# A change to a kernel

A Trainium2 kernel in Tile for eight cores. Each change is traced through the code before it is run; then its result is given, and at the end why.

## The reference

~~~python
import numpy as np
import jax
import jax.numpy as jnp
def _softmax(x, axis=-1):
    return jax.nn.softmax(x, axis=axis)
def _gelu(x):
    return jax.nn.gelu(x, approximate=True)
def _silu(x):
    return jax.nn.silu(x)
def _sigmoid(x):
    return jax.nn.sigmoid(x)
def _layernorm(x, axis=-1, eps=1e-05):
    m = jnp.mean(x, axis=axis, keepdims=True)
    v = jnp.var(x, axis=axis, keepdims=True)
    return (x - m) / jnp.sqrt(v + eps)
def _scatter_add(tgt, idx, src, axis=0):
    return tgt.at[idx].add(src)
def _segment_sum(src, seg, n):
    return jax.ops.segment_sum(src, seg, n)
kernel_name = 'mk_adaln_d1_jaxref_r8_0b6c38'
def setup_float32(seed: int=0):
    np.random.seed(seed)
    _w = jnp.asarray
    def _L0_attn_setup():
        import jax, jax.numpy as jnp
        import numpy as np
        import math
        D_MODEL = 256
        N_HEADS = 16
        D_HEAD = 128
        BATCH = 2
        SEQ = 256
        key = jax.random.key(0)
        ks = jax.random.split(key, 5)
        std = 0.02
        x = jax.random.normal(ks[0], (BATCH, SEQ, D_MODEL), dtype=jnp.float32)
        W_Q = std * jax.random.normal(ks[1], (N_HEADS, D_HEAD, D_MODEL), dtype=jnp.float32)
        W_K = std * jax.random.normal(ks[2], (N_HEADS, D_HEAD, D_MODEL), dtype=jnp.float32)
        W_V = std * jax.random.normal(ks[3], (N_HEADS, D_HEAD, D_MODEL), dtype=jnp.float32)
        W_O = std * jax.random.normal(ks[4], (N_HEADS, D_MODEL, D_HEAD), dtype=jnp.float32)
        return {'x': x, 'W_Q': W_Q, 'W_K': W_K, 'W_V': W_V, 'W_O': W_O}
    _L0_attn_in = _L0_attn_setup()
    def _L0_ffn_setup():
        import jax, jax.numpy as jnp
        import numpy as np
        B, S, D = (4, 256, 256)
        E = 8
        N_SHARE = 2
        N_ROUTED = E - N_SHARE
        H = 1024 // E
        key = jax.random.key(0)
        ks = jax.random.split(key, 12)
        s = 0.02
        return {'x': jax.random.normal(ks[0], (B, S, D), jnp.float32), 'Wg': jax.random.normal(ks[1], (D, E), jnp.float32) * s, 'bg': jnp.zeros((E,), jnp.float32), 'Wgate': jax.random.normal(ks[2], (N_ROUTED, D, H), jnp.float32) * s, 'bgate': jnp.zeros((N_ROUTED, H), jnp.float32), 'Wup': jax.random.normal(ks[3], (N_ROUTED, D, H), jnp.float32) * s, 'bup': jnp.zeros((N_ROUTED, H), jnp.float32), 'Wdown': jax.random.normal(ks[4], (N_ROUTED, H, D), jnp.float32) * s, 'bdown': jnp.zeros((N_ROUTED, D), jnp.float32), 'Ws_up': jax.random.normal(ks[5], (D, N_SHARE * H), jnp.float32) * s, 'bs_up': jnp.zeros((N_SHARE * H,), jnp.float32), 'Ws_down': jax.random.normal(ks[6], (N_SHARE * H, D), jnp.float32) * s, 'bs_down': jnp.zeros((D,), jnp.float32)}
    _L0_ffn_in = _L0_ffn_setup()
    _L0_c = _w((lambda *s: np.random.randn(*s).astype(np.float32) * 0.05)(8, 256))
    _L0_wmod = _w((lambda *s: np.random.randn(*s).astype(np.float32) * 0.05)(256, 6 * 256) * 256 ** (-0.5))
    _d = {'L0_attn_x': _L0_attn_in['x'], 'L0_attn_W_Q': _L0_attn_in['W_Q'], 'L0_attn_W_K': _L0_attn_in['W_K'], 'L0_attn_W_V': _L0_attn_in['W_V'], 'L0_attn_W_O': _L0_attn_in['W_O'], 'L0_ffn_Wg': _L0_ffn_in['Wg'], 'L0_ffn_bg': _L0_ffn_in['bg'], 'L0_ffn_Wgate': _L0_ffn_in['Wgate'], 'L0_ffn_bgate': _L0_ffn_in['bgate'], 'L0_ffn_Wup': _L0_ffn_in['Wup'], 'L0_ffn_bup': _L0_ffn_in['bup'], 'L0_ffn_Wdown': _L0_ffn_in['Wdown'], 'L0_ffn_bdown': _L0_ffn_in['bdown'], 'L0_ffn_Ws_up': _L0_ffn_in['Ws_up'], 'L0_ffn_bs_up': _L0_ffn_in['bs_up'], 'L0_ffn_Ws_down': _L0_ffn_in['Ws_down'], 'L0_ffn_bs_down': _L0_ffn_in['bs_down'], 'L0_c': _L0_c, 'L0_wmod': _L0_wmod}
    _x0 = _d['L0_attn_x']
    _d['L0_attn_x'] = jax.random.normal(jax.random.fold_in(jax.random.key(0), 1), (8, 512, 256), dtype=_x0.dtype)
    del _x0
    return _d
def reference_float32(L0_attn_x, L0_attn_W_Q, L0_attn_W_K, L0_attn_W_V, L0_attn_W_O, L0_ffn_Wg, L0_ffn_bg, L0_ffn_Wgate, L0_ffn_bgate, L0_ffn_Wup, L0_ffn_bup, L0_ffn_Wdown, L0_ffn_bdown, L0_ffn_Ws_up, L0_ffn_bs_up, L0_ffn_Ws_down, L0_ffn_bs_down, L0_c, L0_wmod):
    def _L0_attn_ref(x, W_Q, W_K, W_V, W_O):
        import jax, jax.numpy as jnp
        import numpy as np
        import math
        D_MODEL = 256
        N_HEADS = 16
        D_HEAD = 128
        BATCH = 2
        SEQ = 256
        d_head = W_Q.shape[1]
        seq_len = x.shape[1]
        scale = 1.0 / math.sqrt(d_head)
        q = jnp.einsum('bsd,hed->bhse', x, W_Q)
        k = jnp.einsum('bsd,hed->bhse', x, W_K)
        v = jnp.einsum('bsd,hed->bhse', x, W_V)
        scores = jnp.einsum('bhse,bhme->bhsm', q, k) * scale
        causal = jnp.triu(jnp.ones((seq_len, seq_len), dtype=bool), k=1)
        scores = jnp.where(causal, jnp.float32(-1000000000.0), scores)
        pattern = jax.nn.softmax(scores, axis=-1)
        z = jnp.einsum('bhsm,bhme->bhse', pattern, v)
        out = jnp.einsum('bhse,hde->bsd', z, W_O)
        return out
    def _L0_ffn_ref(x, Wg, bg, Wgate, bgate, Wup, bup, Wdown, bdown, Ws_up, bs_up, Ws_down, bs_down):
        import jax, jax.numpy as jnp
        import numpy as np
        B, S, D = (4, 256, 256)
        E = 8
        N_SHARE = 2
        N_ROUTED = E - N_SHARE
        H = 1024 // E
        b, s, d = x.shape
        T = b * s
        n = Wgate.shape[0]
        xf = x.reshape(T, d)
        gate = xf @ Wg + bg
        vals, ids = jax.lax.top_k(gate, n)
        rows = jnp.arange(T)[:, None]
        masked = jnp.full_like(gate, -jnp.inf).at[rows, ids].set(vals)
        probs = jax.nn.softmax(masked, axis=-1)
        routed_mask = (ids[:, :, None] == jnp.arange(n)).any(axis=1)
        w = probs[:, :n] * routed_mask
        g = jnp.einsum('td,ndh->tnh', xf, Wgate) + bgate
        u = jnp.einsum('td,ndh->tnh', xf, Wup) + bup
        h = jax.nn.silu(g) * u
        eo = jnp.einsum('tnh,nhd->tnd', h, Wdown) + bdown
        routed_out = jnp.einsum('tnd,tn->td', eo, w)
        share = jax.nn.silu(xf @ Ws_up + bs_up) @ Ws_down + bs_down
        return (routed_out + share).reshape(b, s, d)
    x = L0_attn_x
    mod = (_silu(L0_c) @ L0_wmod).reshape(L0_c.shape[0], 6, 1, -1)
    sa, ca, ga, sb, cb, gb = (mod[:, 0], mod[:, 1], mod[:, 2], mod[:, 3], mod[:, 4], mod[:, 5])
    ga = (2 * (ga >= 0) - 1) * jnp.maximum(jnp.abs(ga), 0.25)
    gb = (2 * (gb >= 0) - 1) * jnp.maximum(jnp.abs(gb), 0.25)
    h = _layernorm(x, axis=-1) * (1 + ca) + sa
    x = x + ga * _L0_attn_ref(h, L0_attn_W_Q, L0_attn_W_K, L0_attn_W_V, L0_attn_W_O)
    h = _layernorm(x, axis=-1) * (1 + cb) + sb
    x = x + gb * _L0_ffn_ref(h, L0_ffn_Wg, L0_ffn_bg, L0_ffn_Wgate, L0_ffn_bgate, L0_ffn_Wup, L0_ffn_bup, L0_ffn_Wdown, L0_ffn_bdown, L0_ffn_Ws_up, L0_ffn_bs_up, L0_ffn_Ws_down, L0_ffn_bs_down)
    return x
_drawn_inputs = setup_float32
def setup_float32(seed=0):
    import zlib
    import numpy as np
    out = dict(_drawn_inputs(seed))
    spreads = {'L0_ffn_bg': (0.0, 0.8),
     'L0_ffn_bgate': (0.0, 0.8),
     'L0_ffn_bup': (0.0, 0.8),
     'L0_ffn_bdown': (0.0, 0.8),
     'L0_ffn_bs_up': (0.0, 0.8),
     'L0_ffn_bs_down': (0.0, 1.076)}
    factors = {'L0_attn_W_Q': 8.0,
     'L0_attn_W_K': 8.0,
     'L0_attn_W_V': 6.8,
     'L0_attn_W_O': 6.717,
     'L0_ffn_Wg': 8.0,
     'L0_ffn_Wgate': 8.0,
     'L0_ffn_Wup': 8.0,
     'L0_ffn_Wdown': 8.0,
     'L0_ffn_Ws_up': 4.298,
     'L0_ffn_Ws_down': 4.051}
    for name, (base, spread) in spreads.items():
        noise = np.random.default_rng([zlib.crc32(name.encode()), seed]).standard_normal(out[name].shape)
        drawn = base * np.exp(spread * noise) if base else spread * noise
        out[name] = jnp.asarray(drawn.astype(out[name].dtype))
    for name, factor in factors.items():
        out[name] = (out[name] * factor).astype(out[name].dtype)
    return out
def setup_inputs():
    return {k: jnp.asarray(v).astype(jnp.bfloat16) for k, v in setup_float32(0).items()}
def reference(**inputs):
    out = reference_float32(**{k: v.astype(jnp.float32) for k, v in inputs.items()})
    return jax.tree.map(lambda v: v.astype(jnp.bfloat16), out)
~~~

## The kernel

This version passes the check below.

~~~python
import math
import concourse.bass as bass
import concourse.tile as tile
from concourse import mybir
from concourse.libnrt import ArmIdentity, get_dma_mask_from_physical
F32 = mybir.dt.float32
BF = mybir.dt.bfloat16
ACT = mybir.ActivationFunctionType
ALU = mybir.AluOpType
AX = mybir.AxisListType
POOL = mybir.EngineType.Pool
NH, DH, D, S = 16, 128, 256, 512
NT = 4
TS = ((0, 1, 2), (3,))
NE, H = 6, 128
ZD = 10
SCALE = 1.0 / math.sqrt(DH)
EPS = 1e-5
def input_shard_spec():
    b = ("core_a", "core_b", "hbm")
    return {"L0_attn_x": (b, None, None), "L0_c": (b, None)}
def kernel(tc: tile.TileContext, ins: dict, outs: list) -> None:
    nc = tc.nc
    out = outs[0]
    x = ins["L0_attn_x"]
    with (
        tc.sbuf_pool(name="const", bufs=1) as cst,
        tc.sbuf_pool(name="work", bufs=3) as wk,
        tc.psum_pool(name="ps", bufs=8) as ps,
    ):
        xs = cst.tile([128, NT, D], BF, name="xs")
        rtb = cst.tile([128, 14], BF, name="rtb")
        wmod = cst.tile([128, 2, 6 * D], BF, name="wmod")
        WT = cst.tile([128, 3, 2, NH, 128], BF, name="WT")
        WoT = cst.tile([128, NH, D], BF, name="WoT")
        wg = cst.tile([128, 2, 8], BF, name="wg")
        bg = cst.tile([128, 8], BF, name="bg")
        wga = cst.tile([128, 2, NE, H], BF, name="wga")
        wup = cst.tile([128, 2, NE, H], BF, name="wup")
        wsu = cst.tile([128, 2, 2 * H], BF, name="wsu")
        wdn = cst.tile([128, NE + 2, D], BF, name="wdn")
        bdn = cst.tile([128, D], BF, name="bdn")
        xr = x[0].rearrange("(t p) d -> p t d", p=128)
        cT = cst.tile([128, 2], BF, name="cT")
        nc.sync.dma_start(out=xs[:, 0:2, :], in_=xr[:, 0:2, :])
        nc.scalar.dma_start(out=xs[:, 2:4, :], in_=xr[:, 2:4, :])
        nc.sync.dma_start(out=cT[:], in_=ins["L0_c"][0].rearrange("(k p) -> p k", p=128))
        wmr = ins["L0_wmod"].rearrange("(k p) n -> p k n", p=128)
        def load_t(name, a, b):
            w = ins["L0_attn_" + name][a:b].rearrange("h r c -> (h r) c")
            if name == "W_O":
                dst = WoT[:, a:b, :].rearrange("p h d -> p (h d)")[:, None, :]
            else:
                dst = WT[:, ("W_Q", "W_K", "W_V").index(name), :, a:b, :].rearrange("p k h e -> p k (h e)")
            nc.sync.dma_start_transpose(out=dst, in_=w)
        nc.sync.dma_start(out=wmod[:, :, 0:2 * D], in_=wmr[:, :, 0:2 * D])
        for a, b in ((0, 2), (2, 4)):
            for name in ("W_Q", "W_K", "W_V"):
                load_t(name, a, b)
        nc.sync.dma_start(out=wmod[:, :, 2 * D:], in_=wmr[:, :, 2 * D:])
        for a, b in ((4, 8), (8, 16)):
            for name in ("W_Q", "W_K", "W_V"):
                load_t(name, a, b)
        load_t("W_O", 0, 8)
        def load_ffn(i):
            if i == 0:
                nc.sync.dma_start(out=rtb[:, 0:6], in_=ins["L0_ffn_bgate"].rearrange("n p -> p n"))
                nc.sync.dma_start(out=rtb[:, 6:12], in_=ins["L0_ffn_bup"].rearrange("n p -> p n"))
                nc.sync.dma_start(out=rtb[:, 12:14], in_=ins["L0_ffn_bs_up"].rearrange("(n p) -> p n", p=128))
                nc.sync.dma_start(out=bdn[0:6, :], in_=ins["L0_ffn_bdown"][:, :])
                nc.sync.dma_start(out=bdn[6:7, :], in_=ins["L0_ffn_bs_down"][None, :])
            elif i == 1:
                nc.sync.dma_start(out=wdn[:, 0:NE], in_=ins["L0_ffn_Wdown"].rearrange("n p d -> p n d"))
                nc.sync.dma_start(out=wdn[:, NE:], in_=ins["L0_ffn_Ws_down"].rearrange("(n p) d -> p n d", p=128))
            elif i == 2:
                nc.sync.dma_start(out=wg[:], in_=ins["L0_ffn_Wg"].rearrange("(k p) n -> p k n", p=128))
                nc.sync.dma_start(out=bg[0:1, :], in_=ins["L0_ffn_bg"][None, :])
                nc.sync.dma_start(out=wsu[:], in_=ins["L0_ffn_Ws_up"].rearrange("(k p) n -> p k n", p=128))
            else:
                k = i - 3
                for w, name in ((wga, "L0_ffn_Wgate"), (wup, "L0_ffn_Wup")):
                    nc.sync.dma_start(out=w[:, k], in_=ins[name].rearrange("n (k p) h -> k p n h", p=128)[k])
        ident = cst.tile([128, 128], BF, name="ident")
        nc.gpsimd.memset(ident[:], 1.0)
        nc.gpsimd.affine_select(ident[:], ident[:], [[1, 128]], ALU.is_equal, 0.0, base=0, channel_multiplier=-1)
        mhalf = cst.tile([128, NT], F32, name="mhalf")
        nc.gpsimd.memset(mhalf[:], -0.5)
        nc.gpsimd.memset(bdn[:], 0.0)
        nc.gpsimd.memset(bg[:], 0.0)
        ones = cst.tile([128, 128], BF, name="ones")
        nc.vector.memset(ones[:], 1.0)
        shift = cst.tile([128, 1], F32, name="shift")
        nc.vector.memset(shift[:], -18.0)
        V = cst.tile([128, NT, NH, 130], BF, name="V")
        sel = cst.tile([128, NE, 128], BF, name="sel")
        def ln_stats(src, tiles, name, side=lambda i: None):
            n = len(tiles)
            st = wk.tile([128, n, 6], F32, name="st" + name, tag="st")
            mv = wk.tile([128, n, 2], F32, name="mv" + name, tag="mv")
            rs = wk.tile([128, n], F32, name="rs" + name, tag="rs")
            for i, t in enumerate(tiles):
                nc.vector.bn_stats(st[:, i, :], src[:, t, :])
                side(i)
            for i in range(n):
                nc.vector.bn_aggr(mv[:, i, :], st[:, i, :])
            side(n)
            nc.vector.tensor_scalar(rs[:], mv[:, :, 1], EPS, None, ALU.add)
            nc.gpsimd.tensor_tensor(rs[:], rs[:], mhalf[:, 0:n], ALU.pow)
            return mv, rs
        def ln_apply(src, tiles, dst_bf, stats):
            mv, rs = stats
            for i, t in enumerate(tiles):
                nc.vector.tensor_scalar(dst_bf[:, i, :], src[:, t, :], mv[:, i, 0:1], rs[:, i:i + 1],
                                        ALU.subtract, ALU.mult)
        sc_e = cst.tile([128, 2], F32, name="sc_e")
        sc_r = cst.tile([128, 2], F32, name="sc_r")
        sc_f = cst.tile([128, 2], F32, name="sc_f")
        scT = cst.tile([128, 2, 3], BF, name="scT")
        mod = cst.tile([128, 12], F32, name="mod")
        gcol = cst.tile([128, 4], BF, name="gcol")
        grow = cst.tile([1, 2 * D], BF, name="grow")
        gab = cst.tile([128, 2 * D], BF, name="gab")
        gate = gab[:].rearrange("q (p a) -> q a p", a=4)
        rt = cst.tile([128, 14], F32, name="rt")
        def silu_c(i):
            if i == 0:
                nc.vector.tensor_scalar(sc_e[:], sc_e[:], 1.0, None, ALU.add)
            elif i == 1:
                nc.vector.reciprocal(sc_r[:], sc_e[:])
            elif i == 2:
                nc.vector.tensor_tensor(scT[:, :, 0], cT[:], sc_r[:], ALU.mult)
        def mod_h():
            m_ps = ps.tile([128, 4], F32, name="m_psh", tag="b")
            for j in range(4):
                for k in range(2):
                    nc.tensor.matmul(m_ps[:, j:j + 1], wmod[:, k, j * 128:(j + 1) * 128], scT[:, k, 0:1],
                                     start=(k == 0), stop=(k == 1 and j < 2))
                if j >= 2:
                    nc.tensor.matmul(m_ps[:, j:j + 1], ones[0:1, :], ones[0:1, 0:1], start=False, stop=True)
            nc.vector.tensor_copy(mod[:, 0:4], m_ps[:])
        def silu_split():
            nc.vector.tensor_tensor(sc_f[:], cT[:], sc_r[:], ALU.mult)
            for i in range(3):
                if i:
                    nc.vector.tensor_copy(scT[:, :, i], sc_f[:])
                if i < 2:
                    nc.vector.tensor_tensor(sc_f[:], sc_f[:], scT[:, :, i], ALU.subtract)
        def mod_rest():
            m_ps = ps.tile([128, 8, 3], F32, name="m_psr", tag="b")
            for j in range(4, 12):
                for k in range(2):
                    c = (j if j < 6 else j + 4 if j < 8 else j - 2) * 128
                    w = wmod[:, k, c:c + 128]
                    nc.tensor.matmul(m_ps[:, j - 4, :], w, scT[:, k, :], start=(k == 0), stop=(k == 1))
            nc.vector.tensor_reduce(mod[:, 4:12], m_ps[:], AX.X, ALU.add)
            sg = cst.tile([128, 4], F32, name="gsign")
            m = mod[:, 4:8]
            nc.vector.tensor_scalar(sg[:], m, 0.0, 2.0, ALU.is_ge, ALU.mult)
            nc.vector.tensor_scalar(sg[:], sg[:], -1.0, None, ALU.add)
            nc.vector.tensor_tensor(m, m, sg[:], ALU.mult)
            nc.vector.tensor_scalar(m, m, 0.25, None, ALU.max)
            nc.vector.tensor_tensor(m, m, sg[:], ALU.mult)
            nc.vector.tensor_copy(gcol[:], m)
            nc.vector.tensor_scalar(mod[:, 10:12], mod[:, 10:12], 1.0, None, ALU.add)
        def gate_row(i):
            if i == 0:
                nc.gpsimd.dma_start(out=grow[:], in_=gcol[:])
            else:
                nc.gpsimd.dma_start(out=gab[:], in_=grow[:, None, :].broadcast_to([1, 128, 2 * D]))
        def bias_cols():
            nc.vector.tensor_copy(rt[:], rtb[:])
        hn = cst.tile([128, NT, D], BF, name="hn")
        hT = cst.tile([128, 2, S], BF, name="hT")
        wdg = wdn
        bdg = bdn
        tp1 = {}
        def LN1_t(hf):
            for k in range(2):
                tp = tp1[(hf, k)] = ps.tile([128, 256], BF, name=f"tp{k}{hf}", tag="b")
                for i in range(2):
                    nc.tensor.transpose(tp[:, i * 128:(i + 1) * 128], hn[:, hf * 2 + i, k * 128:(k + 1) * 128],
                                        ident[:])
        def LN1_e(hf):
            c = slice(hf * 256, hf * 256 + 256)
            nc.scalar.activation(hT[:, 0, c], tp1[(hf, 0)][:], ACT.Identity, bias=mod[:, 0:1], scale=mod[:, 2:3])
            nc.vector.tensor_scalar(hT[:, 1, c], tp1[(hf, 1)][:], mod[:, 3:4], mod[:, 1:2], ALU.mult, ALU.add)
        QT = cst.tile([128, NH, S], BF, name="QT")
        KT = cst.tile([128, NH, S], BF, name="KT")
        zT = cst.tile([128, NH, S], BF, name="zT")
        def weights_o(h):
            w = WoT[:, h:h + 2, :].rearrange("e h (a p) -> e h a p", a=2)
            nc.gpsimd.tensor_tensor(w, w, gate[:, None, 0:2, :].broadcast_to([128, 2, 2, 128]), ALU.mult)
        pps = {}
        def proj_pe(h, cs):
            for m in range(2):
                if (h, m) not in pps:
                    pps[(h, m)] = ps.tile([128, S], F32, name=f"qk{h}_{m}", tag="b")
                for k in range(2):
                    nc.tensor.matmul(pps[(h, m)][:, cs], WT[:, m, k, h, :], hT[:, k, cs], start=(k == 0), stop=(k == 1))
        def proj_act(h):
            for m, dst in ((0, QT), (1, KT)):
                nc.scalar.activation(dst[:, h, :], pps.pop((h, m))[:], ACT.Copy)
        def proj(h):
            proj_pe(h, slice(0, S))
            proj_act(h)
        def projv(h):
            for t2 in range(2):
                projv_t(h, t2)
        def projv_t(h, t2):
            p_ps = ps.tile([128, 2, 2, 128], F32, name=f"v{h}_{t2}", tag="b")
            for i in range(2):
                t = t2 * 2 + i
                for k in range(2):
                    nc.tensor.matmul(p_ps[:, i], hT[:, k, t * 128:(t + 1) * 128], WT[:, 2, k, h:h + 2, :],
                                     start=(k == 0), stop=(k == 1))
            nc.vector.tensor_copy(V[:, t2 * 2:t2 * 2 + 2, h:h + 2, 0:128], p_ps[:])
        rls = cst.tile([128, NH, NT], F32, name="rls")
        pts = {}
        zs = {}
        def scores(h, half):
            q0, q1 = TS[half][0] * 128, TS[half][-1] * 128 + 128
            for bi, kts in enumerate(((0,), (1, 2)) if half == 0 else ((0, 1, 2, 3),)):
                n = sum(q1 - max(q0, kt * 128) for kt in kts)
                s_ps = ps.tile([128, n], F32, name=f"s{h}_{half}_{bi}", tag="b")
                P = wk.tile([128, n], BF, name=f"p{h}_{half}_{bi}", tag=f"P{n}_{bi}", bufs=4)
                off, dg = 0, []
                for kt in kts:
                    lo = max(q0, kt * 128)
                    w = q1 - lo
                    nc.tensor.matmul(s_ps[:, off:off + w], KT[:, h, kt * 128:(kt + 1) * 128], QT[:, h, lo:lo + w],
                                     start=True, stop=True)
                    for t in range(lo // 128, q1 // 128):
                        pts[(h, kt, t)] = P[:, off + t * 128 - lo:off + t * 128 - lo + 128]
                    if lo == kt * 128:
                        dg.append(off // 128)
                    off += w
                nc.scalar.activation(P[:], s_ps[:], ACT.Exp, bias=shift[:], scale=SCALE)
                d = P[:].rearrange("p (a b) -> p a b", b=128)[:, dg[0]:dg[-1] + 1:max(1, dg[-1] - dg[0]), :]
                nc.gpsimd.affine_select(d, d, [[0, len(dg)], [1, 128]], ALU.is_ge, 0.0, base=0, channel_multiplier=-1)
        def group(h, half):
            if half == 0:
                return [(h, t) for t in TS[0]], rls[:, h, 0:3], zT[:, h, 0:384]
            return [(h, 3), (h + 1, 3)], rls[:, h:h + 2, 3], zT[:, h:h + 2, 384:512]
        pvs = {}
        def pv(h, half):
            pv_pe(h, half)
            pv_dve(h, half)
        def pv_pe(h, half=1):
            items = group(h, half)[0]
            z_ps = pvs[(h, half)] = ps.tile([128, len(items), 130], F32, name=f"z{h}_{half}", tag="b")
            for i, (g, t) in enumerate(items):
                for kt in range(t + 1):
                    nc.tensor.matmul(z_ps[:, i, 0:129], pts.pop((g, kt, t)), V[:, kt, g, 0:129], start=(kt == 0),
                                     stop=(kt == t))
        def pv_dve(h, half=1):
            items, rl, _ = group(h, half)
            n, z_ps = len(items), pvs.pop((h, half))
            nc.vector.reciprocal(rl, z_ps[:, :, 128])
            z = wk.tile([128, n, 128], BF, name=f"zz{h}_{half}", tag=f"zz{half}", bufs=6)
            nc.vector.tensor_tensor(z[:], z_ps[:, :, 0:128], rl[:, :, None].broadcast_to([128, n, 128]), ALU.mult)
            if half == 0:
                nc.sync.dma_start_transpose(out=zT[:, h, 0:384].rearrange("p (a b) -> p a b", b=128),
                                            in_=z[:].rearrange("p a b -> p (a b)"))
            elif h < ZD:
                nc.sync.dma_start_transpose(out=zT[:, h:h + 2, 384:512], in_=z[:].rearrange("p a b -> p (a b)"))
            else:
                zs[(h, half)] = z
        def ztrans(h):
            if h < ZD:
                return
            items, _, dst = group(h, 1)
            t_ps = ps.tile([128, 2, 128], BF, name=f"zt{h}", tag="b")
            z = zs.pop((h, 1))
            for i in range(2):
                nc.tensor.transpose(t_ps[:, i, :], z[:, i, :], ident[:])
            nc.vector.tensor_copy(dst, t_ps[:])
        acc = {}
        def wout(h, half):
            if h == 0:
                for t in TS[half][0::2]:
                    n = min(2, TS[half][-1] + 1 - t)
                    a = ps.tile([128, n, D], F32, name=f"o{t}", tag="b")
                    for i in range(n):
                        acc[t + i] = a[:, i, :], i == 0
            for t in TS[half]:
                a, first = acc[t]
                nc.tensor.matmul(a, zT[:, h, t * 128:(t + 1) * 128], WoT[:, h, :],
                                 start=(h == 0 and first), stop=(h == NH - 1), skip_group_check=True)
            if h == NH - 1:
                for t in TS[half]:
                    nc.vector.tensor_tensor(x2[:, t, :], acc[t][0], xs[:, t, :], ALU.add)
        x2 = cst.tile([128, NT, D], F32, name="x2")
        TN = [len(t) for t in TS]
        ws = [cst.tile([128, TN[i], 8], BF, name=f"w{i}") for i in range(2)]
        for i in range(2):
            nc.vector.memset(ws[i][:], 1.0)
        h2T_ = [cst.tile([128, 2, TN[i] * 128], BF, name=f"h2T{i}") for i in range(2)]
        hid_ = [cst.tile([128, NE + 2, TN[i] * 128], BF, name=f"hid{i}") for i in range(2)]
        wT_ = [cst.tile([128, TN[i] * 128], BF, name=f"wT{i}") for i in range(2)]
        st2 = {}
        rtr = {}
        def ln2_stats(half, side=lambda i: None):
            st2[half] = ln_stats(x2, TS[half], f"2{half}", side)
        def ln2_norm(half):
            hn2 = wk.tile([128, TN[half], D], BF, name=f"hn2_{half}", tag=f"hn2{half}", bufs=1)
            ln_apply(x2, TS[half], hn2, st2[half])
            st2[half] = hn2
        def ln2_a(half):
            ln2_stats(half)
            ln2_norm(half)
        def ln2_b(half):
            hn2, h2T = st2[half], h2T_[half]
            tps = []
            for k in range(2):
                tp = ps.tile([128, TN[half] * 128], BF, name=f"tp2{half}_{k}", tag="b")
                tps.append(tp)
                for i in range(TN[half]):
                    nc.tensor.transpose(tp[:, i * 128:(i + 1) * 128], hn2[:, i, k * 128:(k + 1) * 128], ident[:])
            nc.scalar.activation(h2T[:, 0, :], tps[0][:], ACT.Identity, bias=mod[:, 8:9], scale=mod[:, 10:11])
            nc.vector.tensor_scalar(h2T[:, 1, :], tps[1][:], mod[:, 11:12], mod[:, 9:10], ALU.mult, ALU.add)
        def router_a(half):
            h2T, n = h2T_[half], TN[half]
            gt_ps = ps.tile([128, n, 8], F32, name=f"gt{half}", tag="b")
            for i in range(n):
                for k in range(2):
                    nc.tensor.matmul(gt_ps[:, i, :], h2T[:, k, i * 128:(i + 1) * 128], wg[:, k, :],
                                     start=(k == 0), stop=False)
                nc.tensor.matmul(gt_ps[:, i, :], ones[:], bg[:], start=False, stop=True)
            gl = wk.tile([128, n, 8], F32, name=f"gl{half}", tag=f"gl{half}", bufs=1)
            srt = wk.tile([128, n, 8], F32, name=f"srt{half}", tag=f"srt{half}", bufs=1)
            msk = wk.tile([128, n, 8], F32, name=f"msk{half}", tag=f"msk{half}", bufs=1)
            sm = wk.tile([128, n], F32, name=f"sm{half}", tag=f"sm{half}", bufs=1)
            for i in range(n):
                nc.vector.max(srt[:, i, :], gt_ps[:, i, :])
            nc.vector.tensor_tensor(gl[:], gt_ps[:], srt[:, :, 0:1].broadcast_to([128, n, 8]), ALU.subtract)
            nc.scalar.activation(gl[:], gl[:], ACT.Tanh, scale=0.5)
            nc.vector.tensor_tensor(msk[:], gt_ps[:], srt[:, :, 5:6].broadcast_to([128, n, 8]), ALU.is_ge)
            rtr[half] = gl, msk, sm
        def router_c(half, side=lambda: None):
            gl, msk, sm = rtr[half]
            nc.vector.scalar_tensor_tensor(msk[:], gl[:], 1.0, msk[:], ALU.add, ALU.mult)
            nc.vector.tensor_scalar(gl[:], gl[:], -1.0, 1.0, ALU.mult, ALU.add)
            side()
            nc.vector.reciprocal(gl[:], gl[:])
        def router_d(half):
            for i in range(3):
                router_e(half, i)
        def router_e(half, i):
            gl, msk, sm = rtr[half]
            if i == 0:
                nc.vector.tensor_tensor(gl[:], msk[:], gl[:], ALU.mult)
            if i == 1:
                nc.vector.tensor_reduce(sm[:], gl[:], AX.X, ALU.add)
            if i < 2:
                return
            nc.vector.reciprocal(sm[:], sm[:])
            nc.vector.tensor_tensor(ws[half][:, :, 0:6], gl[:, :, 0:6],
                                    sm[:, :, None].broadcast_to([128, TN[half], 6]), ALU.mult)
        def router_b(half):
            w_ps = ps.tile([8, TN[half] * 128], BF, name=f"wps{half}", tag="b")
            for i in range(TN[half]):
                nc.tensor.transpose(w_ps[:, i * 128:(i + 1) * 128], ws[half][:, i, :], ident[:])
            nc.scalar.activation(wT_[half][0:8, :], w_ps[:], ACT.Copy)
            if half == 0:
                for n in range(NE):
                    (nc.sync if n < NB else nc.gpsimd).dma_start(out=wB[:, n, :], in_=wT_[0][n:n + 1, None, :].broadcast_to([1, 128, 384]))
        y = hn
        NB = 4
        wB = cst.tile([128, NE, 384], BF, name="wB")
        gus = {}
        def gu_pe(half, n, js=(0, 1)):
            h2T, N = h2T_[half], TN[half] * 128
            if (half, n) not in gus:
                if half == 0:
                    gu = [ps.tile([128, N], F32, name=f"gu{half}_{n}_{j}", tag="b")[:] for j in range(2)]
                else:
                    t = ps.tile([128, 2, N], F32, name=f"gu{half}_{n}", tag="b")
                    gu = [t[:, 0], t[:, 1]]
                gus[(half, n)] = [gu, None]
            for j in js:
                for k in range(2):
                    w = (wga, wup)[j][:, k, n, :] if n < NE else wsu[:, k, j * 128:(j + 1) * 128]
                    nc.tensor.matmul(gus[(half, n)][0][j], w, h2T[:, k, :], start=(k == 0), stop=(k == 1))
        def gu_act(half, n):
            hid, e = hid_[half], gus[(half, n)]
            if n < NE:
                if e[1] is None:
                    e[1] = wk.tile([128, TN[half] * 128], BF, name=f"sg{half}_{n}", tag=f"sg{half}" if (half, n) not in ((0, 4), (0, 5)) else f"sgx{n}", bufs=4 if (half, n) not in ((0, 4), (0, 5)) else 1)
                nc.scalar.activation(e[1][:], e[0][0], ACT.Silu, bias=rt[:, n:n + 1])
            else:
                for j in range(2):
                    nc.scalar.activation(hid[:, NE + j, :], e[0][j], ACT.Silu, bias=rt[:, 12 + j:13 + j])
        def gu_mm(half, n):
            gu_pe(half, n)
            gu_act(half, n)
        def gu_dve(half, n):
            if n < NE:
                gu, sg = gus.pop((half, n))
                nc.vector.scalar_tensor_tensor(hid_[half][:, n, :], gu[1], rt[:, 6 + n:7 + n], sg[:], ALU.add, ALU.mult)
        def ffn_gu(half, n):
            gu_mm(half, n)
            gu_dve(half, n)
        def ffn_w(half, n):
            if half == 0:
                h = hid_[0][:, n, :]
                (nc.gpsimd if n < 2 else nc.vector).tensor_tensor(h, h, wB[:, n, :], ALU.mult)
                return
            wb = ps.tile([128, 3, 128], F32, name=f"wb{half}_{n}", tag="b")
            for j in range(3):
                nc.tensor.matmul(wb[:, j], sel[:, n + j, :], wT_[half][:], start=True, stop=True)
            wbs = wk.tile([128, 3, 128], BF, name=f"wbs{half}_{n}", tag="wbs", bufs=3)
            nc.scalar.activation(wbs[:], wb[:], ACT.Copy)
            h = hid_[1][:, n:n + 3, :]
            nc.vector.tensor_tensor(h, h, wbs[:], ALU.mult)
        def ffn_down(half, i, mid=None, at=0):
            hid, wT, t = hid_[half], wT_[half], TS[half][i]
            y_ps = ps.tile([128, D], F32, name=f"y{half}_{i}", tag="b")
            for k, n in enumerate(((0, NE, NE + 1, 4, 5, 2, 1, 3), (NE, NE + 1, 0, 1, 2, 3, 4, 5))[half]):
                nc.tensor.matmul(y_ps[:], hid[:, n, i * 128:(i + 1) * 128], wdg[:, n, :], start=(k == 0), stop=False)
                if mid and k == at:
                    mid()
            nc.tensor.matmul(y_ps[:], wT[:, i * 128:(i + 1) * 128], bdg[:], start=False, stop=True)
            nc.vector.tensor_tensor(y[:, t, :], y_ps[:], x2[:, t, :], ALU.add)
        def own(t):
            nc.scalar.dma_start(out=out[0, t * 128:(t + 1) * 128], in_=y[:, t, :])
        def last_tile(p, what):
            if "s" in what:
                scores(2 * p, 1)
                scores(2 * p + 1, 1)
            if "v" in what:
                pv(2 * p - 2, 1)
            if "z" in what and p >= 2:
                ztrans(2 * p - 4)
            for g in (2 * p - 10, 2 * p - 9) if "o" in what else ():
                wout(g, 1)
        def row_check():
            ok = wk.tile([128, 2, NH * NT], BF, name="ok", tag="ok", bufs=1)
            r = rls[:].rearrange("p a b -> p (a b)")
            nc.gpsimd.tensor_scalar(ok[:, 0], r, 1e-22, None, ALU.is_ge)
            nc.gpsimd.tensor_scalar(ok[:, 1], r, 1e22, None, ALU.is_le)
            return ok
        def row_sum(ok):
            n = wk.tile([128, 1], BF, name="okn", tag="okn", bufs=1)
            with nc.allow_low_precision("an exact integer count, at most 128 a partition"):
                nc.vector.tensor_reduce(n[:], ok[:].rearrange("p a b -> p (a b)"), AX.X, ALU.add)
            return n
        def row_total(n):
            c_ps = ps.tile([1, 1], F32, name="c_ps", tag="b")
            flag = cst.tile([1, 1], mybir.dt.int32, name="flag")
            nc.tensor.matmul(c_ps[:], ones[:, 0:1], n[:], start=True, stop=True)
            nc.vector.tensor_copy(flag[:], c_ps[:])
            return flag
        def safe_attention():
            nc.vector.tensor_copy(x2[:], xs[:])
            fs = ps.tile([128, S], F32, name="fs", tag="b")
            ft = ps.tile([128, S], BF, name="ft", tag="b")
            with tc.For_i(0, NH) as h:
                hs = bass.ds(h, 1)
                for t in range(NT):
                    n = (t + 1) * 128
                    s_ps, t_ps, z_ps, o_ps = fs[:, 0:n], ft[:, 0:n], fs[:, 0:128], fs[:, 128:128 + D]
                    nc.tensor.matmul(s_ps, QT[:, hs, t * 128:n], KT[:, hs, 0:n], start=True, stop=True)
                    sm = wk.tile([128, S], F32, name=f"fsm{t}", tag="fsm", bufs=2)
                    nc.scalar.activation(sm[:, 0:n], s_ps, ACT.Copy, scale=SCALE)
                    nc.gpsimd.affine_select(sm[:, n - 128:n], sm[:, n - 128:n], [[-1, 128]], ALU.is_ge, -1e9, base=0,
                                            channel_multiplier=1)
                    mx = wk.tile([128, 2], F32, name=f"fmx{t}", tag="fmx", bufs=1)
                    nc.vector.tensor_reduce(mx[:, 0:1], sm[:, 0:n], AX.X, ALU.max)
                    nc.vector.tensor_scalar(sm[:, 0:n], sm[:, 0:n], mx[:, 0:1], None, ALU.subtract)
                    nc.scalar.activation(sm[:, 0:n], sm[:, 0:n], ACT.Exp, accum_out=mx[:, 1:2])
                    nc.vector.reciprocal(mx[:, 1:2], mx[:, 1:2])
                    P = wk.tile([128, S], BF, name=f"fp{t}", tag="P512_0", bufs=4)
                    nc.vector.tensor_scalar(P[:, 0:n], sm[:, 0:n], mx[:, 1:2], None, ALU.mult)
                    for kt in range(t + 1):
                        nc.tensor.transpose(t_ps[:, kt * 128:(kt + 1) * 128], P[:, kt * 128:(kt + 1) * 128], ident[:])
                    PT = wk.tile([128, S], BF, name=f"fpt{t}", tag="P512_0", bufs=4)
                    nc.vector.tensor_copy(PT[:, 0:n], t_ps)
                    for kt in range(t + 1):
                        nc.tensor.matmul(z_ps, V[:, kt, hs, 0:128], PT[:, kt * 128:(kt + 1) * 128],
                                         start=(kt == 0), stop=(kt == t))
                    nc.vector.tensor_copy(zT[:, hs, t * 128:n], z_ps)
                    nc.tensor.matmul(o_ps, zT[:, hs, t * 128:n], WoT[:, hs, :], start=True, stop=True)
                    nc.vector.tensor_tensor(x2[:, t, :], x2[:, t, :], o_ps, ALU.add)
        def redo():
            safe_attention()
            for half in range(2):
                ln2_a(half)
                ln2_b(half)
                if half == 0:
                    router_a(0)
                    router_c(0)
                    router_d(0)
                    router_b(0)
                    for n in range(6):
                        gu_pe(0, n)
                        if n < 4:
                            gu_act(0, n)
                        if n < 3:
                            gu_dve(0, n)
        def prep_ffn(n):
            w = (wdn[:, n] if n < NE + 2 else bdn[:]).rearrange("h (a p) -> h a p", a=2)
            nc.gpsimd.tensor_tensor(w, w, gate[:, 2:4, :], ALU.mult)
        gath = cst.tile([128, 7, NT, D], BF, name="gath")
        def warm(name, n, cols=256):
            d_ps = ps.tile([128, cols], F32, name="warm" + name, tag="b")
            for i in range(n):
                nc.tensor.matmul(d_ps[:].rearrange("p (a b) -> p a b", b=128), ones[:],
                                 ones[:, None, :].broadcast_to([128, cols // 128, 128]), start=True, stop=True)
        def at(f, h, *a):
            if 0 <= h < NH:
                f(h, *a)
        nc.gpsimd.memset(V[:, :, 0:2, 128:130], 1.0)
        ALL = {mybir.EngineType.PE, POOL, mybir.EngineType.SP, mybir.EngineType.DVE, mybir.EngineType.Activation}
        with tc.manual_schedule(engines=ALL):
            nc.scalar.activation(sc_e[:], cT[:], ACT.Exp, scale=-1.0)
            sta = ln_stats(xs, (0, 1), "1a", lambda i: silu_c(i - 2))
            silu_c(1)
            stb = ln_stats(xs, (2, 3), "1b", lambda i: silu_c(i + 2))
            warm("a", 18)
            mod_h()
            ln_apply(xs, (0, 1), hn, sta)
            warm("b", 3)
            LN1_t(0)
            ln_apply(xs, (2, 3), hn[:, 2:4, :], stb)
            LN1_e(0)
            warm("c", 1)
            LN1_t(1)
            LN1_e(1)
            proj_pe(0, slice(0, 256))
            projv_t(0, 0)
            nc.gpsimd.memset(V[:, :, 2:NH, 128:130], 1.0)
            silu_split()
        with tc.manual_schedule(engines={mybir.EngineType.PE, POOL, mybir.EngineType.SP}):
            proj_pe(0, slice(256, S))
            proj_act(0)
            projv_t(0, 1)
            proj(1)
            wos = {5: 0, 7: 2, 8: 4, 9: 6, 10: 8, 11: 10, 12: 12, 13: 14}
            wouts = {h: (h - 6,) for h in range(6, 10)} | {10: (4, 5), 11: (6, 7), 12: (8, 9)}
            wouts |= {12: (8,), 13: (9,), 14: (10, 11), 15: (12,)} | {17: (13,), 18: (14,), 19: (15,)}
            for h in range(NH + 4):
                at(scores, h, 0)
                if h % 2 == 1:
                    at(projv, h + 1)
                if h < NH - 1:
                    at(pv, h - 1, 0)
                at(proj, h + 2)
                for g in wouts.get(h, ()) if h != NH - 1 else ():
                    wout(g, 0)
                if h in wos:
                    weights_o(wos[h])
                if h == 1:
                    mod_rest()
                if 2 <= h < 4:
                    gate_row(h - 2)
                if h == 4:
                    load_t("W_O", 8, 16)
                if 5 <= h < 10:
                    load_ffn(h - 5)
                if h == 1:
                    nc.gpsimd.memset(sel[:], 1.0)
                if h == 3 or h == 4:
                    for w in wT_[h - 3:h - 2]:
                        nc.gpsimd.memset(w[:], 0.0)
                if h == 2:
                    nc.gpsimd.affine_select(sel[:], sel[:], [[1, NE], [0, 128]], ALU.is_equal, 0.0, base=0,
                                            channel_multiplier=-1)
                if h >= NH - 1:
                    last_tile(h - NH + 1, "s")
                if h == NH - 1:
                    pv(h - 1, 0)
                    for g in wouts[h]:
                        wout(g, 0)
                if h == NH:
                    pv(NH - 1, 0)
                if h >= NH:
                    last_tile(h - NH + 1, "v" if h == NH else "vz")
                if 9 <= h < 15:
                    prep_ffn(h - 9)
                elif h >= 17:
                    prep_ffn(h - 11)
        with tc.manual_schedule(engines=ALL):
            last_tile(5, "s")
            ln2_stats(0)
            last_tile(5, "vzo")
            last_tile(6, "svzo")
            bias_cols()
            last_tile(7, "s")
            ln2_norm(0)
            last_tile(7, "vzo")
            wout(6, 1)
            pv_pe(14)
            wout(7, 1)
            pv_dve(14)
            ln2_b(0)
            nc.scalar.activation(sc_e[:], h2T_[0][:, 0, 0:2], ACT.Silu)
            ok = row_check()
            for g in range(8, 12):
                wout(g, 1)
            last_tile(8, "z")
            last_tile(9, "z")
            router_a(0)
            gu_pe(0, 0, (0,))
            gu_act(0, 0)
            def rest():
                for g in range(12, 16):
                    wout(g, 1)
                gu_pe(0, 0, (1,))
            oks = row_sum(ok)
            router_c(0, rest)
            ln2_stats(1, lambda i: router_e(0, i))
            router_e(0, 2)
            nc.gpsimd.memset(gath[:, :, 0, 0], 0.0)
            gu_mm(0, 1)
            ln2_norm(1)
            gu_dve(0, 0)
            gu_mm(0, 2)
            flag = row_total(oks)
            router_b(0)
            gu_mm(0, 3)
            gu_dve(0, 1)
            ln2_b(1)
            gu_dve(0, 2)
            gu_mm(0, 4)
            gu_dve(0, 3)
            gu_mm(0, 5)
        total = nc.values_load(flag[0:1, 0:1], min_val=0, max_val=256 * NH * NT,
                               skip_runtime_bounds_check_because="two tests of 128 * NH * NT rows")
        with tc.If(total != 256 * NH * NT, preferred_fallthrough_block=False):
            redo()
        with tc.manual_schedule(engines={mybir.EngineType.PE, POOL, mybir.EngineType.DVE, mybir.EngineType.Activation}):
            gu_pe(1, 0)
            router_a(1)
            gu_act(1, 0)
            ffn_w(0, 0)
            gu_dve(0, 4)
            gu_mm(0, 6)
            ffn_w(0, 1)
            gu_dve(0, 5)
            ffn_w(0, 4)
            ffn_w(0, 5)
            ffn_w(0, 2)
            gu_mm(1, 1)
            ffn_w(0, 3)
            gu_mm(1, 2)
            gu_mm(1, 3)
            router_c(1, lambda: gu_dve(1, 0))
            gu_mm(1, 4)
            ffn_down(0, 0)
            router_e(1, 0)
            gu_dve(1, 1)
            router_e(1, 1)
            gu_dve(1, 2)
            router_e(1, 2)
            gu_dve(1, 3)
            gu_dve(1, 4)
            ffn_gu(1, 5)
            ffn_gu(1, 6)
            ffn_down(0, 1, lambda: router_b(1), 7)
            own(0)
            def w1():
                ffn_w(1, 0)
                ffn_w(1, 3)
            ffn_down(0, 2, w1, 2)
            own(1)
            own(2)
            ffn_down(1, 0)
            own(3)
        arms = [ArmIdentity(k, n=128) for k in range(128)]
        by_logical = {a.logical: a.pa for a in arms}
        pieces = [(0, 1), (1, 2), (2, 3), (3, 4)]
        with tc.collective(replica_groups=[list(range(8))], shared_outs=[gath[:]], sems=len(pieces)) as cc:
            for arm in tc.SwitchCoreId([POOL, mybir.EngineType.SP], n=128):
                r = arm.logical % 8
                base = arm.logical - r
                dst = by_logical[base]
                for (t0, t1), recv in zip(pieces, cc.sems):
                    if r == 0:
                        inc = sum(bin(get_dma_mask_from_physical(by_logical[base + k].phys, dst.phys)).count("1")
                                  for k in range(1, 8))
                        cc.wait_entry_barrier(synchronizes=[gath[:, :, t0:t1, :]])
                        cc.wait_inc(recv, inc, acquire=[gath[:, :, t0:t1, :]])
                        for t in range(t0, t1):
                            nc.sync.dma_start(out=out[1:8, t * 128:(t + 1) * 128].rearrange("r p d -> p r d"),
                                              in_=gath[:, :, t, :])
                    else:
                        cc.remote_dma(gath[:, r - 1, t0:t1, :], y[:, t0:t1, :], remote_sem=recv, pid=dst.pnc,
                                      routing_id=dst.rid,
                                      dma_engine_mask=get_dma_mask_from_physical(arm.pa.phys, dst.phys))
~~~

## The check

Each version is built for the chip and then run in the instruction-level simulator with its race detector on. The run must end, and the outputs must be finite and agree with the reference within bounds. A version can fail by a data race, a semaphore race, a deadlock, NaN or inf, wrong values, a read of memory that it has not written, or a refusal by the build. The simulator fills memory that was never written with NaN and refuses most reads of bytes that still belong to an earlier tile. Tile gives a tile its slot at its first write; tiles of one tag take their slots in the order in which the code first writes them, while other ready work may be reordered; a deadlock over slots is found when the kernel is built.

## Change 1, to the kernel above

~~~diff
--- before.py
+++ after.py
@@ -589,8 +589,8 @@
             ln2_norm(0)
             last_tile(7, "vzo")
             wout(6, 1)
+            wout(7, 1)
             pv_pe(14)
-            wout(7, 1)
             pv_dve(14)
             ln2_b(0)
             nc.scalar.activation(sc_e[:], h2T_[0][:, 0, 0:2], ACT.Silu)
@@ -656,7 +656,7 @@
             gu_dve(1, 4)
             ffn_gu(1, 5)
             ffn_gu(1, 6)
-            ffn_down(0, 1, lambda: router_b(1), 7)
+            ffn_down(0, 1, lambda: router_b(1), 8)
             own(0)
             def w1():
                 ffn_w(1, 0)
~~~

### Trace

1. The diff, hunk by hunk.
 - Hunk 1 moves `wout(7, 1)` from after `pv_pe(14)` to before it. It touches the PSUM accumulator `acc[3]`, `zT[:, 7, 384:512]`, `WoT[:, 7, :]`, and the order of TensorE work around the tile `z14_1` of tag "b".
 - Hunk 2 changes the last argument of `ffn_down(0, 1, lambda: router_b(1), 7)` from 7 to 8. It touches the point at which `router_b(1)` is emitted, and through it the PSUM tile `wps1` (tag "b"), `ws[1]` and `wT_[1]`.

2. Hunk 1, operands. Is `zT[:, 7, 384:512]` written before the moved matmul? `group(6, 1)` covers heads 6 and 7. `last_tile(4, "vz")` runs at h = 19 and calls `pv(6, 1)`; as 6 < ZD = 10, `pv_dve` issues `dma_start_transpose(out=zT[:, h:h + 2, 384:512], ...)`. The same DMA feeds `wout(6, 1)`, one call earlier in TensorE's order. The moved matmul therefore needs no completion that its predecessor did not already need.

3. Hunk 1, slots and accumulation. `acc[3]` is first written by `wout(0, 1)` in `last_tile(5, "vzo")`, whose group list is 0 and 1; `last_tile(6)` gives 2 and 3, and `last_tile(7)` gives 4 and 5. Heads 6 and 7 follow, then 8 to 15. Only head 0 has `start=True` on this tile, and `stop` comes at head 15. The order of heads stays 0, 1, ..., 15.

4. Could `pv_pe(14)` behind `wout(7, 1)` close a cycle over the eight slots? `wout(7, 1)` allocates nothing and waits only on work issued earlier. `pv_pe(14)` takes P tiles from `scores(14, 1)` and `scores(15, 1)` of `last_tile(7, "s")`, as before, and `pv_dve(14)` still follows it. The order of first writes in tag "b" is unchanged here, so this hunk adds no wait edge that points backwards.

5. Hunk 2, the loop by hand. `ffn_down(0, 1, mid, 8)` runs `for k, n in enumerate(((0, NE, NE + 1, 4, 5, 2, 1, 3), ...)[half])`. The tuple for half 0 has eight entries: k = 0 with n = 0, k = 1 with n = 6, k = 4 with n = 5, and last k = 7 with n = 3. The test is `if mid and k == at`. With `at` = 7 it was met on the last trip; with `at` = 8 no trip meets it. After the loop only the bias matmul and the add follow, and neither calls `mid`.

6. Is `router_b(1)` called anywhere else? The main path has `router_b(0)`; `redo` also calls only `router_b(0)`. The last schedule has no other call. So `w_ps` of half 1 is never created, the transpose of `ws[1]` is never emitted, and `wT_[1][0:8, :]` never receives `nc.scalar.activation(wT_[half][0:8, :], w_ps[:], ACT.Copy)`.

7. Does that leave `wT_[1]` unwritten, which would be NaN? At h = 4 the loop `for w in wT_[h - 3:h - 2]` picks `wT_[1:2]` and runs `nc.gpsimd.memset(w[:], 0.0)` over all 128 partitions and 128 columns. The later reads find finite zeros in a live bufs=1 tile, so neither an unwritten read nor NaN arises. One fewer tile in tag "b" takes away a slot demand and adds none.

8. What the zeros do. `w1` runs `ffn_w(1, 0)` and `ffn_w(1, 3)`; each forms `wb` from `sel[:, n + j, :]` and `wT_[1]`, giving all zeros, and `tensor_tensor(h, h, wbs[:], ALU.mult)` sets `hid_[1][:, 0:6, :]` to zero. In `ffn_down(1, 0)` the six routed matmuls add nothing. The closing matmul `wT[:, ...]` by `bdg` also adds nothing: rows 0 to 5 lose the expert biases, and row 6, normally weighted by the 1.0 in `ws[1]`, loses `bs_down`.

9. Size. Tile 3 (rows 384 to 511) of every core keeps only `x2` plus the unbiased shared expert. `bs_down` is drawn with spread 1.076 and the gate magnitude is at least 0.25, so its loss alone is about 0.27 rms or more per element, against outputs of order one; the routed output is missing too. All eight cores send or store this tile.

10. Weighing. Hunk 1 is a harmless reorder. Hunk 2 drops the router weights of the last tile on every schedule, with no wait left hanging, since the consumers depend on the memset alone. The forecast is a run that ends with finite but wrong values in a quarter of the rows.

Verdict before the run: it gives wrong values (chance of passing: 2 in 100).

### Result

The version gave wrong values.

~~~text
AssertionError: relative error 2.242608e-01 > 2e-2
assert 0.22426080796599854 < 0.02
~~~

## Trying a fix

Steps 5 and 6 already found the fault: `at` = 8 is met on no trip of the eight-entry loop, so `router_b(1)` is never emitted. The message's relative error 0.224 against the bound 0.02 fits steps 8 and 9, the last tile without routed output, expert biases and `bs_down`. The changed argument of `ffn_down` is at fault.

~~~diff
--- before.py
+++ after.py
@@ -421,4 +421,6 @@
                     mid()
             nc.tensor.matmul(y_ps[:], wT[:, i * 128:(i + 1) * 128], bdg[:], start=False, stop=True)
+            if mid and at == 8:
+                mid()
             nc.vector.tensor_tensor(y[:, t, :], y_ps[:], x2[:, t, :], ALU.add)
         def own(t):
~~~

With `at` = 8 the callback now runs once, after the bias matmul that closes the group of `y0_1`, so the transposes of `ws[1]` and the copy into `wT_[1]` precede `w1` and its readers. `w1` keeps `at` = 2. The new risk is slot order in tag "b": `wps1` is still first written after `y0_1` and before `y0_2`, as in the passing kernel, and the add that frees `y0_1` waits for nothing from the callback. The reorder of `wout(7, 1)` stays and looks harmless. Chance of passing: 94 in 100.

The patched version passed the check.

The run confirms that emitting `router_b(1)` after the bias matmul of `y0_1` restores the values; the patched version was not run on a chip. The patch cures the fault and keeps both hunks: 8 now means a point behind the last matmul. The move of `wout(7, 1)` was not run alone. The added test knows only 8, so a callback with a larger `at` would still be dropped silently; no printed call passes one.

## Why change 1 failed

The rule comes from the code: a callback under `if mid and k == at` is emitted only if `at` is an index that the loop reaches. The argument 7, the last index for eight entries, protected these lines before the change. A chip would be harmed too: the instructions are absent from the program, so it would compute with the same zeros (not run).

The trace in hindsight. Step 5 decided it, and steps 6 to 8 carry the missing call to the zeros correctly.

Step 9 is false in "the unbiased shared expert": `gu_act` still applies `bias=rt[:, 12 + j:13 + j]`, which is `bs_up`; only `bs_down` is lost. Its "outputs of order one" is an estimate, not a printed figure.

The first result settles that the zeros give finite wrong values, with no NaN reported. The patched version keeps the moved `wout(7, 1)` and builds and passes, so the conclusion of step 4 holds there: the move closes no slot cycle.

To carry over. When a change alters the index at which a loop fires a callback, count the loop's entries and check that some trip still meets it. If none does, follow what the skipped call would have written, since a buffer zeroed earlier makes the loss finite and silent.
